# A change to a kernel

A Trainium2 kernel in raw Bass. Each change is traced through the code before it is run; then its result is given, and at the end why.

## The inputs

The reference program's inputs, by name, type and shape:

~~~text
x: float32 [6250, 96]
src: int32 [200000]
dst: int32 [200000]
edge_attr_17: float32 [200000, 17]
edge_attr_32: float32 [200000, 32]
L0_gnn_W: float32 [96, 96]
L0_gnn_b: float32 [96]
L1_gnn_mW1: float32 [128, 96]
L1_gnn_mb1: float32 [96]
L1_gnn_mW2: float32 [96, 96]
L1_gnn_mb2: float32 [96]
L1_gnn_gW1: float32 [128, 96]
L1_gnn_gb1: float32 [96]
L1_gnn_gW2: float32 [96, 1]
L1_gnn_gb2: float32 [1]
L1_gnn_uW1: float32 [192, 96]
L1_gnn_ub1: float32 [96]
L1_gnn_uW2: float32 [96, 96]
L1_gnn_ub2: float32 [96]
L1_gnn_ln_g: float32 [96]
L1_gnn_ln_b: float32 [96]
L2_gnn_W1: float32 [96, 17]
L2_gnn_b1: float32 [96]
L2_gnn_W2: float32 [96, 96]
L2_gnn_b2: float32 [96]
L2_gnn_Ws: float32 [96, 96]
L2_gnn_bs: float32 [96]
L2_gnn_Wn: float32 [96, 96]
L2_gnn_bn: float32 [96]
L3_gnn_W_in: float32 [96, 96]
L3_gnn_b_in: float32 [96]
L3_gnn_gcn_W: float32 [3, 96, 96]
L3_gnn_gcn_b: float32 [3, 96]
L3_gnn_W_out: float32 [96, 96]
L3_gnn_b_out: float32 [96]
~~~

## The kernel

This version passes the check below. Parts that the changes do not touch are left out, as marked.

~~~python
import numpy as np
import concourse.bass as bass
from concourse import mybir
from contextlib import ExitStack
F32 = mybir.dt.float32
I32 = mybir.dt.int32
BF16 = mybir.dt.bfloat16
F16 = mybir.dt.float16
ALU = mybir.AluOpType
ACT = mybir.ActivationFunctionType
AX = mybir.AxisListType
SP, PE, DVE, POOL, ACTE = (mybir.EngineType.SP, mybir.EngineType.PE, mybir.EngineType.DVE,
                           mybir.EngineType.Pool, mybir.EngineType.Activation)
P = 128
N, D, E = 6250, 96, 200000
EA, EB = 32, 17
NB = -(-N // P)
NP = NB * P
FULL = N // P
REST = N - FULL * P
SC = 16
# ... lines 22 to 41 left out
WD = 256
NW = -(-NP // WD)
WB = 5
BUCKETS = NB * NW
NB_BITS = 64
BASE = 0x20000000
GK = 8
LOG_P = 7
PARTS = E // P + BUCKETS
Q2 = -(-PARTS // GK)
T2 = Q2 * GK
HB = 4
# ... lines 54 to 61 stand in the diff
OCN = 8
OC = COLS // OCN
HEAVY = 1024
HV = SN // HEAVY
SB = NB + HV
NC = 3
CB = SB // NC
PANEL_COLS = tuple(min(2 * WD, NP - 2 * k * WD) for k in range(NK))
assert CB * NC == SB and PANEL_COLS[NK - 1] == P
assert TP <= 2 * SN and NK <= 13 and KEYS > E + P and NW <= 1 << WB and COLS % OCN == 0
ZR = 8
GB = 7
# ... lines 74 to 77 left out
        self.sem = ctx.enter_context(nc.semaphore(name))
# ... lines 79 to 83 left out
def turns(eng, stages, n=Q, unroll=GPI):
    def place(i, s, lag):
        q = i * unroll + (s - lag)
        if isinstance(i, int) and not 0 <= q < n:
# ... lines 88 to 98 left out
    with eng.Fori(1, n // unroll) as i:
# ... lines 100 to 102 left out
def wait_past(eng, sem, base, q):
    if isinstance(q, int) and q <= 0:
        return
    eng.wait_ge(sem, base + q)
def graph_kernel(nc, x_in, src_in, dst_in, e17, e32, w):
    out_h = w["out"]
    top = ExitStack()
    with top:
        def sem(name):
            return Signal(top, nc, name)
        def sbuf(name, shape, dt=F32, ctx=top):
            return ctx.enter_context(nc.sbuf_tensor(name, shape, dt))
        pairs_h = nc.dram_tensor("sorted_pairs", (ROWS, 2), I32, kind="Internal").ap()
# ... lines 116 to 123 left out
        ends_h = nc.dram_tensor("panel_ends", (NB, NK), I32, kind="Internal").ap()
        adj_h = nc.dram_tensor("adjacency", (NK * P, SB * 2 * WD), F16, kind="Internal").ap()
# ... lines 126 to 128 left out
        disorder = sbuf("disorder", [1, 1], I32)
        rdeg = sbuf("rdeg", [P, NB])
        dinv = sbuf("dinv", [P, NB])
        iota = sbuf("iota", [P, P])
# ... lines 133 to 140 left out
        zeros = sbuf("zeros", [P, ZR * EA])
# ... lines 142 to 160 left out
        heavy_at = sbuf("heavy_at", [P, HV], I32)
# ... lines 162 to 164 left out
        accT = sbuf("accT", [D + 1, NP], F32, mid)
        tile_col = sbuf("tile_col", [1, T], I32, mid)
        tile_row = sbuf("tile_row", [1, T], I32, mid)
        tile_node = sbuf("tile_node", [P, T], F32, mid)
        src_all = sbuf("src_all", [P, T], I32, mid)
        lane_all = sbuf("lane_all", [P, T], F32, mid)
        loaded = sem("loaded")
        made = sem("made")
# ... lines 173 to 190 left out
        turned_kept = sem("turned_kept")
        product = sem("product")
        product_kept = sem("product_kept")
        hidden = sem("hidden")
        hidden_kept = sem("hidden_kept")
        stage_in = [sem(f"stage_in{k}") for k in range(2)]
        placed = sem("placed")
        scattered = [[sem(f"scattered_{a}{k}") for a in ("pairs", "a", "b")] for k in range(2)]
        scatter_go = sem("scatter_go")
        idx_ready = [sem(f"idx_ready{k}") for k in range(GPI)]
# ... lines 201 to 206 stand in the diff
        fields = sem("fields")
        hot = sem("hot")
        summed = sem("summed")
        added = sem("added")
        attrT = sem("attrT")
        attrT_kept = sem("attrT_kept")
        edge_mm = sem("edge_mm")
        edge_used = sem("edge_used")
        edge_act = sem("edge_act")
        edge_mm2 = sem("edge_mm2")
# ... lines 217 to 242 left out
        emptied = sem("emptied")
        nothing = sem("nothing")
        panel_kept = sem("panel_kept")
# ... lines 246 to 260 left out
        def dyn(start, n):
            return bass.ds(start, n)
        sort_ctx = ExitStack()
        with sort_ctx:
            def tmp(name, shape, dt=F32):
                return sbuf(name, shape, dt, sort_ctx)
            dst_i = tmp("dst_i", [P, COLS], I32)
            src_i = tmp("src_i", [P, COLS], I32)
            pairs = tmp("pairs", [P, COLS, 2], I32)
            next_i = tmp("next_i", [P, 1], I32)
            next_f = tmp("next_f", [P, 1])
            bad = tmp("bad", [P, 1])
            blk_i = tmp("blk_i", [P, COLS], I32)
# ... lines 274 to 286 left out
            tiles_i = tmp("tiles_i", [P, NB], I32)
# ... lines 288 to 300 left out
            HC = SC // 2
            st_a = tmp("st_a", [P, 2, HC, EA])
            st_b = tmp("st_b", [P, 2, HC, EB])
            pair_ring = tmp("pair_ring", [P, 2, HC, 2], I32)
            pos_ring = tmp("pos_ring", [P, 2, HC], I32)
            no_pair = tmp("no_pair", [P, 2], I32)
# ... lines 307 to 311 left out
            with nc.Block("sort") as block:
                @block.sync
                def _(sp):
# ... lines 315 to 326 left out
                    sp.dma_start(attr_a_h[PADDED:ROWS, :], zeros[:, 0:EA]).then_inc(tails.sem, 16)
                    sp.dma_start(attr_b_h[PADDED:ROWS, :], zeros[:, 0:EB]).then_inc(tails.sem, 16)
# ... lines 329 to 364 left out
                def _(g):
                    g.iota(iota[:, :], [[1, P]], base=0, channel_multiplier=0,
                           allow_small_or_imprecise_dtypes=True).then_inc(made.sem, 1)
                    g.iota(tile_no[:, :], [[1, T]], base=0, channel_multiplier=0,
                           allow_small_or_imprecise_dtypes=True).then_inc(made.sem, 1)
                    g.iota(row_f[:, :], [[P, T]], base=0, channel_multiplier=0,
                           allow_small_or_imprecise_dtypes=True).then_inc(made.sem, 1)
                    g.iota(pos[:, :], [[1, COLS]], base=1, channel_multiplier=COLS,
                           allow_small_or_imprecise_dtypes=True).then_inc(made.sem, 1)
                    g.memset(ident[:, :], 0.0).then_inc(made.sem, 1)
                    g.memset(ones_p[:, :], 1.0).then_inc(made.sem, 1)
                    g.memset(before[:, :], 1.0).then_inc(made.sem, 1)
                    g.wait_ge(made.sem, 7)
                    g.affine_select(out=ident[:, :], in_=ident[:, :], compare_op=ALU.not_equal, fill=1.0,
                                    base=0, pattern=[[-1, P]], channel_multiplier=1).then_inc(made.sem, 1)
                    g.affine_select(out=before[:, :], in_=before[:, :], compare_op=ALU.is_gt, fill=0.0,
                                    base=0, pattern=[[1, P]], channel_multiplier=-1).then_inc(made.sem, 1)
                    g.memset(block_w[:, :], float(P)).then_inc(made.sem, 1)
                MADE = 10
                @block.vector
                def _(v):
# ... lines 386 to 411 left out
                    v.wait_ge(made.sem, MADE)
                    n0 = vec.n
                    with v.Fori(0, GS) as i:
                        for k in range(GB):
# ... lines 416 to 418 left out
                            v.tensor_scalar(mask_h[:, k % 3, :], blk_h[:, :], iota[:, dyn(b, 1)], None, ALU.is_equal,
                                            ALU.add, accum_out=count[:, dyn(b, 1)]).then_inc(vec.sem, 1)
# ... lines 421 to 443 left out
                    chain(v, vec, v.tensor_scalar(tile_no[:, :], tile_no[:, :], start_col[:, 0:1], None,
                                                  ALU.is_ge))
                    v.tensor_copy(diag[:, :], diag[:, :]).then_inc(steps_up.sem, 1)
                    v.wait_ge(columns.sem, 1)
                    for c in range(4):
                        cs = slice(c * PC, (c + 1) * PC)
                        chain(v, vec, v.tensor_scalar(tile_node[:, cs], ps[:, 2 + c, 0:PC], -float(P), None, ALU.add))
# ... lines 451 to 455 left out
                    chain(v, vec, v.tensor_scalar(tile_row[:, :], row_f[:, :], float(PADDED), None, ALU.min))
                @block.tensor
                def _(pe):
                    pe.wait_ge(made.sem, MADE)
# ... lines 460 to 474 left out
            def is_unsorted(eng):
                return nc.values_load_multi_w_load_instructions(
                    disorder[0:1, 0:1], [eng], min_val=0, max_val=1,
                    skip_runtime_bounds_check_because="a count of at most one")[1][0] == 1
            with nc.Block("arrange") as block:
# ... lines 480 to 484 left out
                def both(eng, body):
                    for k in range(2):
                        body(0, k)
                    with eng.Fori(1, ST) as i:
# ... lines 489 to 491 left out
                def _(sp):
                    def load(i, k, last):
                        col = i * SC + k * HC
                        for a in (1, 2):
                            wait_past(sp, scattered[k][a].sem, 0, i * (16 * HC))
                        for st, rows, flat in ((st_a, a_rows, e32), (st_b, b_rows, e17)):
                            sp.dma_start(st[0:96, k], rows[0:96, dyn(col, HC), :]).then_inc(stage_in[k].sem, 16)
                            sp.dma_start(st[96:P - 1, k],
                                         rows[96:P - 1, dyn(col, HC), :]).then_inc(stage_in[k].sem, 16)
                            if last:
                                sp.dma_start(st[P - 1:P, k].rearrange("p j c -> p (j c)"),
                                             flat[dyn(col + (P - 1) * COLS, HC), :]
                                             .rearrange("(o j) c -> o (j c)", o=1)).then_inc(stage_in[k].sem, 16)
                            else:
                                sp.sem_inc(stage_in[k].sem, 16)
                    with sp.If(is_unsorted(SP)):
                        load(0, 0, True)
                        load(0, 1, True)
                        with sp.Fori(1, LT) as i:
                            load(i, 0, True)
                            load(i, 1, True)
                        with sp.Fori(LT, ST) as i:
# ... lines 514 to 520 left out
                def _(v):
                    with v.If(is_unsorted(DVE)):
                        n0 = n_if = vec.n
                        with v.Fori(0, NB) as b:
                            v.tensor_scalar(mask[:, :], blk_f[:, :], iota[:, dyn(b, 1)], None,
                                            ALU.is_equal).then_inc(vec.sem, 1)
                            v.wait_ge(vec.sem, n0 + b * 3 + 1)
                            v.tensor_tensor_scan(rank[:, :], ones_c[:, :], mask[:, :], offs[:, dyn(b, 1)],
                                                 ALU.mult, ALU.add).then_inc(vec.sem, 1)
                            v.wait_ge(vec.sem, n0 + b * 3 + 2)
                            v.sem_inc(passed_v.sem, 1)
                            v.copy_predicated(pos[:, :], mask[:, :].bitcast(I32), rank[:, :]).then_inc(vec.sem, 1)
# ... lines 533 to 537 left out
                        def body(i, k):
                            cols = dyn(i * SC + k * HC, HC)
# ... lines 540 to 544 left out
                    with v.Else():
                        v.sem_inc(vec.sem, vec.n - n_if)
                @block.gpsimd
                def _(g):
                    with g.If(is_unsorted(POOL)):
                        def body(i, k):
                            g.wait_ge(placed.sem, i * 2 + k + 1)
                            g.wait_ge(stage_in[k].sem, (i + 1) * 96)
                            g.sem_inc(scatter_go.sem, 1)
                            for j in range(HC):
                                for a, (to, of) in enumerate(((pairs_h, pair_ring), (attr_a_h, st_a),
                                                              (attr_b_h, st_b))):
                                    g.indirect_dma_start(
                                        out=to, out_offset=bass.IndirectOffsetOnAxis(ap=pos_ring[:, k, j:j + 1], axis=0),
                                        in_=of[:, k, j, :], in_offset=None).then_inc(scattered[k][a].sem, 16)
                        both(g, body)
                        for k in range(2):
                            for a in range(3):
# ... lines 563 to 569 stand in the diff
                return sbuf(name, shape, dt, adj_ctx)
            spare = h1[:, :, :].rearrange("p a b -> p (a b)")
# ... lines 572 to 577 stand in the diff
                def stmp(name, shape, dt=F32):
                    return sbuf(name, shape, dt, ctx)
                ends_k = stmp("ends_k", [P, 2, COLS], I32)
                src_k, dst_k = ends_k[:, 0, :], ends_k[:, 1, :]
                work = ends_k[:, :, :].rearrange("p a b -> p (a b)").bitcast(F32)
                src_b = stmp("src_b", [P, COLS], BF16)
                dst_w = stmp("dst_w", [P, COLS], BF16)
                both_keys = stmp("keys", [P, 2 * SN])
                keys = [both_keys[:, k * SN:(k + 1) * SN] for k in range(2)]
                keys_i = [t.bitcast(I32) for t in keys]
                shared = stmp("shared", [P, max(3 * T2, (NB + NW) * OC // 2)])
                onehots = shared[:, 0:(NB + NW) * OC // 2].bitcast(BF16).rearrange("p (a b) -> p a b", b=OC)
                table = shared[:, 0:3 * T2].rearrange("p (t c) -> p t c", c=3)
                part_rows = shared[:, 0:TP].rearrange("p (k e) -> p k e", e=P)
                part_keys = both_keys[:, 0:TP].bitcast(I32)
                part_tile = accT[32:33, 0:TP].bitcast(I32)
                part_at = stmp("part_at", [P, KC], I32)
                run_i = stmp("run_i", [P, 4, HV], I32)
                run_f = stmp("run_f", [P, 3, HV])
                lane_no = stmp("lane_no", [P, 1], I32)
                lane_gray = stmp("lane_gray", [P, 1], I32)
                sign_i = stmp("sign_i", [P, 8], I32)
                sign = stmp("sign", [P, 8])
                before2 = src_all[0:NB, 0:NB].bitcast(F32)
                ones2 = src_all[0:NB, NB:2 * NB].bitcast(F32)
                ones_w = stmp("ones_w", [NB, NW])
                row_no = stmp("row_no", [NB, 2])
                cnt = stmp("cnt", [NB, NW])
                til_i = stmp("til_i", [NB, NW], I32)
                til = stmp("til", [NB, NW])
                first_i = stmp("first_i", [NB, NW], I32)
                totals = stmp("totals", [NB, 2])
                prefix = stmp("prefix", [NB, 4])
                cnt_end = stmp("cnt_end", [NB, NW])
                til_end = stmp("til_end", [NB, NW])
                til_place = stmp("til_place", [NB, NW + 1])
# ... lines 614 to 620 stand in the diff
                ps_p = ctx.enter_context(nc.psum_tensor("ps_prefix", [P, 512], F32))
                block = ctx.enter_context(nc.Block("keys"))
                m0, v0 = MADE, vec.n
                @block.gpsimd
                def _(g):
# ... lines 626 to 636 stand in the diff
                    g.wait_ge(starts_go.sem, 1)
                    for w_no in range(NW + 1):
                        g.indirect_dma_start(
                            out=starts_h, out_offset=bass.IndirectOffsetOnAxis(ap=put_at[:, w_no:w_no + 1], axis=0),
                            in_=info[:, w_no, :], in_offset=None).then_inc(starts_put.sem, 16)
                    g.wait_ge(keys_out.sem, 16)
                    g.wait_ge(part_at_in.sem, 16)
                    for k in range(KC):
                        g.indirect_dma_start(
                            out=part_rows[:, k, :], out_offset=None, in_=keys_h,
                            in_offset=bass.IndirectOffsetOnAxis(ap=part_at[:, k:k + 1], axis=0))\
                            .then_inc(part_in[k // 4].sem, 16)
                def step(v, ins):
                    ins.then_inc(sorted_step.sem, 1)
                    sorted_step.n += 1
                def settle(v):
                    v.wait_ge(sorted_step.sem, sorted_step.n)
                def link(v, ins):
                    step(v, ins)
                    settle(v)
                def pair_up(v, cur, group, low, alternate):
# ... lines 658 to 671 left out
                    for a, b, small, large, down in cut:
                        if down:
                            small, large = large, small
                        step(v, v.tensor_tensor(small, a, b, ALU.min))
                        step(v, v.tensor_tensor(large, a, b, ALU.max))
# ... lines 677 to 681 left out
                def count_chunk(v, c):
# ... lines 683 to 685 left out
                    for k in range(NB):
                        v.tensor_scalar(onehots[:, k, :], src_b[:, cols], float(k), None, ALU.is_equal)
                    for k in range(NW):
                        last = v.tensor_scalar(onehots[:, NB + k, :], dst_w[:, cols], float(k), None, ALU.is_equal)
                    last.then_inc(onehot_ready.sem, 1)
                def place_buckets(v):
                    v.wait_ge(onehot_used.sem, OCN)
                    def rank_by_block(size, end, k):
# ... lines 694 to 697 left out
                        link(v, v.tensor_tensor_scan(end[:, :], ones_w[:, :], size[:, :], prefix[:, 2 * k:2 * k + 1],
                                                     ALU.mult, ALU.add))
                    step(v, v.memset(ones_w[:, :], 1.0))
                    link(v, v.tensor_copy(cnt[:, :], ps_c[0:NB, 0:NW]))
                    rank_by_block(cnt, cnt_end, 0)
                    step(v, v.tensor_scalar(til[:, :], cnt_end[:, :], -1.0, 0.0, ALU.add, ALU.max))
                    link(v, v.tensor_tensor(cnt[:, :], cnt_end[:, :], cnt[:, :], ALU.subtract))
                    step(v, v.tensor_copy(til_i[:, :], til[:, :]))
                    link(v, v.tensor_copy(first_i[:, :], cnt[:, :]))
                    step(v, v.tensor_scalar(til_i[:, :], til_i[:, :], LOG_P, None, ALU.logical_shift_right))
                    link(v, v.tensor_scalar(first_i[:, :], first_i[:, :], LOG_P, None, ALU.logical_shift_right))
                    step(v, v.tensor_copy(til[:, :], til_i[:, :]))
                    link(v, v.tensor_copy(cnt[:, :], first_i[:, :]))
                    link(v, v.tensor_tensor(til[:, :], til[:, :], cnt[:, :], ALU.subtract))
                    link(v, v.tensor_scalar(til[:, :], til[:, :], 1.0, 1.0, ALU.add, ALU.max))
                    rank_by_block(til, til_end, 1)
                    step(v, v.tensor_copy(end_i[:, 0:NW // 2], til_end[:, 1:NW:2]))
# ... lines 715 to 721 stand in the diff
                    step(v, v.tensor_tensor(til_place[:, 0:NW], til_end[:, :], til[:, :], ALU.subtract))
                    link(v, v.tensor_tensor(til_place[:, NW:NW + 1], prefix[:, 3:4], row_no[:, 0:1], ALU.add))
                    place_panels(v)
                    v.tensor_copy(put_at[:, :], til_place[:, :]).then_inc(starts_go.sem, 1)
                def place_panels(v):
# ... lines 727 to 744 stand in the diff
                    keep = bucket
                    link(v, v.tensor_scalar(keep, table[:, :, 0], 0.0, None, ALU.is_equal))
                    link(v, v.tensor_tensor(work[:, 0:T2], keep, table[:, :, 0], ALU.add))
                    link(v, v.tensor_tensor_scan(spare[:, 0:T2], keep, work[:, 0:T2], 0.0, ALU.mult, ALU.add))
                    step(v, v.memset(part_tile[:, T2:TP], 0))
                    v.tensor_scalar(part_tile[:, 0:T2], spare[32:33, 0:T2], -1.0, float(KEYS // P - 1),
                                    ALU.add, ALU.min).then_inc(part_tile_in.sem, 1)
                    to, count = part_to[:, 0, :], part_to[:, 1, :]
                    packed = work[0:1, 0:T2]
                    link(v, v.tensor_tensor_scan(packed, keep[0:1], table[0:1, :, 2], 0.0, ALU.mult, ALU.add))
                    link(v, v.tensor_copy(to, packed))
                    link(v, v.tensor_scalar(count, to, 12, None, ALU.logical_shift_right))
                    step(v, v.tensor_scalar(to, to, 4095, None, ALU.bitwise_and))
                    v.wait_ge(part_tile_in.sem, 1)
                    link(v, v.tensor_tensor_scan(spare[:, 0:T2], keep, table[:, :, 1], 0.0, ALU.mult, ALU.add))
                    step(v, v.memset(part_bucket[:, T2:TP], 0.0))
                    link(v, v.tensor_scalar(bucket, spare[:, 0:T2], float(-P), None, ALU.mult))
                def take_heavy(v, cur):
# ... lines 763 to 766 left out
                    step(v, v.tensor_scalar(real, first, 1.0, None, ALU.is_lt))
                    link(v, v.tensor_tensor(same, first, last, ALU.is_equal))
                    step(v, v.tensor_scalar(run_i[:, 0, :], bits, 13, (NB_BITS - 1) * P, ALU.logical_shift_right,
                                            ALU.bitwise_and))
                    step(v, v.tensor_scalar(run_i[:, 1, :], bits, 8, P - 1, ALU.logical_shift_right, ALU.bitwise_and))
                    step(v, v.tensor_scalar(run_i[:, 2, :], bits, 7, ((1 << WB) - 1) * WD, ALU.logical_shift_right,
                                            ALU.bitwise_and))
                    step(v, v.tensor_scalar(run_i[:, 3, :], bits, WD - 1, None, ALU.bitwise_and))
                    link(v, v.tensor_tensor(same, same, real, ALU.mult))
                    step(v, v.tensor_tensor(run_i[:, 0, :], run_i[:, 0, :], run_i[:, 1, :], ALU.bitwise_or))
                    step(v, v.tensor_tensor(run_i[:, 2, :], run_i[:, 2, :], run_i[:, 3, :], ALU.bitwise_or))
                    step(v, v.tensor_scalar(heavy_w[:, :], same, float(HEAVY), None, ALU.mult))
                    link(v, v.tensor_scalar(other, same, -1.0, 1.0, ALU.mult, ALU.add))
                    step(v, v.tensor_copy(heavy_to[:, :], run_i[:, 2, :]))
                    step(v, v.tensor_copy(real, run_i[:, 0, :]))
                    for k in range(HV):
                        step(v, v.tensor_scalar(runs[:, k, :], runs[:, k, :], other[:, k:k + 1], same[:, k:k + 1],
                                                ALU.mult, ALU.add))
                    settle(v)
                    link(v, v.tensor_tensor(real, real, same, ALU.mult))
# ... lines 787 to 789 left out
                def _(v):
                    chain(v, vec, v.memset(src_k[96:P, LAST:COLS], 2 * NP))
                    chain(v, vec, v.memset(dst_k[96:P, LAST:COLS], 0))
                    v.wait_ge(made.sem, m0 + ADJ_MADE)
                    link(v, v.tensor_scalar(lane_gray[:, :], lane_no[:, :], 1, None, ALU.logical_shift_right))
                    link(v, v.tensor_tensor(lane_gray[:, :], lane_gray[:, :], lane_no[:, :], ALU.bitwise_xor))
                    step(v, v.tensor_scalar(sign_i[:, 0:1], lane_no[:, :], 1, None, ALU.bitwise_and))
                    for k in range(7):
                        step(v, v.tensor_scalar(sign_i[:, k + 1:k + 2], lane_gray[:, :], k, 1,
                                                ALU.logical_shift_right, ALU.bitwise_and))
                    settle(v)
                    link(v, v.tensor_scalar(sign[:, :], sign_i[:, :], -2.0, 1.0, ALU.mult, ALU.add))
                    step(v, v.memset(keys[0][:, COLS:SN], 1.0))
# ... lines 803 to 805 left out
                    step(v, v.tensor_copy(src_b[:, :], piece))
                    link(v, v.tensor_scalar(key, piece, 20, None, ALU.logical_shift_left))
                    link(v, v.tensor_scalar(piece, src_k, P - 1, 8, ALU.bitwise_and, ALU.logical_shift_left))
                    link(v, v.tensor_tensor(key, key, piece, ALU.bitwise_or))
                    link(v, v.tensor_scalar(piece, dst_k, 8, None, ALU.logical_shift_right))
                    step(v, v.tensor_copy(dst_w[:, :], piece))
                    link(v, v.tensor_scalar(src_k, piece, 15, None, ALU.logical_shift_left))
                    link(v, v.tensor_tensor(key, key, src_k, ALU.bitwise_or))
                    link(v, v.tensor_scalar(piece, dst_k, WD - 1, BASE, ALU.bitwise_and, ALU.bitwise_or))
                    link(v, v.tensor_tensor(key, key, piece, ALU.bitwise_or))
# ... lines 816 to 823 left out
                    for k in range(LOG_SN, LOG_SN + 8):
                        flip = k - LOG_SN
                        settle(v)
                        step(v, v.tensor_scalar(keys[cur][:, :], keys[cur][:, :], sign[:, flip:flip + 1], None, ALU.mult))
# ... lines 828 to 841 left out
                    piece_i = piece.bitcast(I32)
                    link(v, v.tensor_scalar(piece_i, part_keys, 8, 0xFFFFF, ALU.logical_shift_right, ALU.bitwise_and))
                    step(v, v.tensor_scalar(part_keys, part_keys, WD - 1, None, ALU.bitwise_and))
                    link(v, v.tensor_copy(piece, piece_i))
                    step(v, v.tensor_tensor(lanes[:, 0, :], piece, part_bucket[:, :], ALU.add))
                    link(v, v.tensor_copy(lanes[:, 1, :], part_keys))
                @block.sync
                def _(sp):
# ... lines 850 to 856 left out
                    sp.dma_start(starts_h.rearrange("(p j) c -> p (j c)", p=P),
                                 zeros[:, 0:TT * 3 // P]).then_inc(starts_zero.sem, 16)
# ... lines 859 to 862 left out
                    sp.wait_ge(starts_put.sem, 16 * (NW + 1))
                    sp.dma_start(table.rearrange("p t c -> p (t c)"),
                                 starts_h[0:T2, :].rearrange("(o t) c -> o (t c)", o=1)
                                 .to_broadcast([P, 3 * T2])).then_inc(starts_in.sem, 16)
                    with sp.If(is_unsorted(SP)):
                        sp.sem_inc(copied.sem, 16 * COPIES)
                    with sp.Else():
                        for to, of, c in ((attr_a_h, e32, EA), (attr_b_h, e17, EB)):
# ... lines 871 to 875 left out
                            sp.dma_start(to[E:PADDED, :].rearrange("(p j) c -> p (j c)", j=ZR),
                                         zeros[0:(PADDED - E) // ZR, 0:ZR * c]).then_inc(copied.sem, 16)
# ... lines 878 to 885 left out
                def _(pe):
                    def count(c):
                        pe.wait_ge(onehot_ready.sem, c + 1)
                        for k in range(OC):
                            last = pe.matmul(ps_c[0:NB, 0:NW], onehots[:, 0:NB, k], onehots[:, NB:NB + NW, k],
# ... lines 891 to 915 left out
                def _(a):
                    for n, (at, cur) in enumerate(turns_at):
                        for b in range(4):
                            a.wait_ge(sort_turned.sem, 4 * n + b + 1)
                            a.activation(keys[1 - cur][:, b * 512:(b + 1) * 512], ps_t[:, b, :],
                                         ACT.Copy).then_inc(sort_kept.sem, 1)
                    by_k = part_keys.bitcast(F32).rearrange("p (t n) -> p n t", n=KC)
                    for n in range(0, KC, 4):
                        a.wait_ge(part_turned.sem, n // 4 + 1)
                        a.activation(by_k[:, n:n + 4, :], ps_t[:, n // 4 % 4, :].rearrange("p (k t) -> p k t", t=P),
                                     ACT.Copy).then_inc(part_kept.sem, 1)
            with ExitStack() as ctx:
                def btmp(name, shape, dt=F32):
                    return sbuf(name, shape, dt, ctx)
                src_hot = btmp("src_hot", [P, HB, GK // HK, P, HK], BF16)
                dst_hot = btmp("dst_hot", [P, HB, GK // HK, WD, HK], BF16)
                panels = btmp("panels", [P, NK, 2 * WD], F16)
                target = btmp("target", [P, 2 * WD])
                heavy_cell = btmp("heavy_cell", [P, NK, HV, 2 * WD], F16)
                ps_b = ctx.enter_context(nc.psum_tensor("ps_blocks", [P, BANKS * 2 * WD], F32))
                block = ctx.enter_context(nc.Block("adjacency"))
                no_lanes = btmp("no_lanes", [P, 2 * WD], BF16)
# ... lines 938 to 940 left out
                def _(v):
                    v.memset(no_lanes[:, :], 0.0).then_inc(nothing.sem, 1)
                    def hots(q, turn, r):
                        past(v, block_mm, (q - (HB - 1)) * GK)
                        v.sem_inc(passed_v.sem, 1)
                        for n in range(GK // HK):
                            lane = [lanes[:, k, dyn(q * GK + n * HK, HK)].unsqueeze(1) for k in range(2)]
                            v.tensor_tensor(src_hot[:, r, n, :, :], iota_h[:, 0:P, :],
                                            lane[0].to_broadcast([P, P, HK]), ALU.is_equal)
                            v.tensor_tensor(dst_hot[:, r, n, :, :], iota_h[:, :, :],
                                            lane[1].to_broadcast([P, WD, HK]), ALU.is_equal).then_inc(ends_hot.sem, 1)
                    turns(v, [(hots, 0)], Q2, HB)
                @block.tensor
                def _(pe):
                    pe.wait_ge(nothing.sem, 1)
                    for b in range(BANKS):
# ... lines 957 to 970 stand in the diff
                                      start=False, stop=True, skip_group_check=True).then_inc(block_mm.sem, 1)
# ... lines 972 to 991 stand in the diff
                @block.gpsimd
                def _(g):
                    g.iota(target[:, :], [[1, 2 * WD]], base=0, channel_multiplier=0,
                           allow_small_or_imprecise_dtypes=True).then_inc(made.sem, 1)
                    g.wait_ge(made.sem, MADE + ADJ_MADE + 1)
                    for k in range(NK):
                        for n in range(HV):
                            last = g.tensor_scalar(heavy_cell[:, k, n, 0:PANEL_COLS[k]], target[:, 0:PANEL_COLS[k]],
                                                   heavy_to[:, n:n + 1], float(-2 * WD * k), ALU.subtract, ALU.is_equal)
                        last.then_inc(heavy_cells.sem, 1)
                    for k in range(NK):
                        cols = PANEL_COLS[k]
# ... lines 1004 to 1009 stand in the diff
                    def send(i):
                        for k in range(NK):
                            sp.wait_ge(panel_kept.sem, i * NK + k + 1)
                            sp.sem_inc(sent.sem, 1)
                            sp.dma_start(adj_h[k * P:(k + 1) * P, dyn(i * PANEL_COLS[k], PANEL_COLS[k])],
                                         panels[:, k, 0:PANEL_COLS[k]]).then_inc(panel_out[k].sem, 16)
                    send(0)
                    with sp.Fori(1, NB) as i:
                        send(i)
                    for k in range(NK):
# ... lines 1020 to 1022 left out
        def spread(t, s):
            return t[:, step_of(s)].unsqueeze(2).to_broadcast([P, GB, D])
        def norm_steps(block, src, dst, sq, finish):
            c0, q0 = centred.n, squared.n
            @block.vector
            def _(v):
                def sums(s):
                    b = step_of(s)
                    chain(v, vec, v.reduce_sum(s_sum[:, b], src[:, b, :], AX.X))
                    chain(v, vec, v.tensor_scalar(s_sum[:, b], s_sum[:, b], 1.0 / D, None, ALU.mult))
# ... lines 1033 to 1044 left out
                chain(v, variance, v.tensor_scalar(s_var[:, :], s_var[:, :], 1.0 / D, EPS, ALU.mult, ALU.add))
# ... lines 1046 to 1068 left out
        def keep_turned(a, ps, dstT, s):
            a.activation(dstT[0:D, s * GB * P:(s + 1) * GB * P],
                         ps[0:D, s % 2, :, :, :].rearrange("p a b c -> p (a b c)")[:, 0:GB * P],
                         ACT.Copy).then_inc(turned_kept.sem, 1)
        def norm_relu(table, turned_to=None, ones=(), clear=True):
            with nc.psum_tensor(nc_name("psT"), [P, 2, 2, 4, P], F32) as ps, nc.Block() as block, \
                    nc.sbuf_tensor(nc_name("sq"), [P, NB, D], F32) as sq:
                n0, t0, k0 = normed.n, turned.n, turned_kept.n
                def finish(v, s):
                    b = step_of(s)
                    v.scalar_tensor_tensor(out=h[:, b, :], in0=h[:, b, :], scalar=0.0, in1=spread(s_rstd, s),
                                           op0=ALU.max, op1=ALU.mult).then_inc(normed.sem, 1)
# ... lines 1081 to 1085 left out
                def _(g):
                    for k, t in enumerate(ones):
                        if k:
                            g.wait_ge(made.sem, made.n + k)
                        g.memset(t, 1.0).then_inc(made.sem, 1)
                    if clear and ones:
                        g.wait_ge(made.sem, made.n + len(ones))
                    if clear:
                        g.memset(accT[:, :], 0.0).then_inc(made.sem, 1)
                made.n += len(ones) + (1 if clear else 0)
# ... lines 1096 to 1141 left out
        def multiply_panels(pe, ring, nodes, width, ps, turn, need, after):
            def panel(k, blocks):
                cols = blocks * P
                for c in range(NC):
                    pe.wait_ge(adj_in[c].sem, (k + (turn * NK + 1)) * 16)
                    pe.sem_inc(passed_t.sem, 1)
                    if isinstance(k, int) and k == 0 and need[c]:
                        pe.wait_ge(rows_split.sem, need[c])
                    for pair in range(0, blocks, 2):
                        of_pair = range(pair, min(pair + 2, blocks))
                        if c == 0:
                            if turn or not isinstance(k, int) or k > 0:
                                pe.wait_ge(pair_kept[pair // 2].sem, k + turn * (NK - pair // 2))
                                pe.sem_inc(passed_t.sem, 1)
# ... lines 1156 to 1243 left out
        def graph_layers():
            cur = h
            with ExitStack() as ctx:
# ... lines 1247 to 1299 left out
                def _(pe):
                    def turn_panel(layer, n, blocks):
                        pe.wait_ge(updated[0].sem, n + 1)
                        pe.sem_inc(passed_t.sem, 1)
                        if blocks > 2:
                            pe.wait_ge(updated[1].sem, n + 1 - layer)
                            pe.sem_inc(passed_t.sem, 1)
                        wait_past(pe, curT_kept.sem, 0, n)
                        pe.sem_inc(passed_t.sem, 1)
# ... lines 1309 to 1311 left out
                    def weights(n, blocks, wt, rows):
                        pe.wait_ge(curT_kept.sem, n + 1)
                        pe.sem_inc(passed_t.sem, 1)
                        wait_past(pe, next_kept.sem, 0, n)
                        pe.sem_inc(passed_t.sem, 1)
# ... lines 1317 to 1340 left out
                def _(a):
                    for n in range(LAYERS * NK):
# ... lines 1343 to 1348 left out
                        a.activation(curT[0:D, 0:cols], psT[0:D, 0:cols], ACT.Copy).then_inc(curT_kept.sem, 1)
# ... lines 1350 to 1406 left out
        def transpose_nodes(src, dstT):
            with nc.psum_tensor(nc_name("psT"), [P, 2, 2, 4, P], F32) as ps, nc.Block() as block:
# ... lines 1409 to 1422 left out
        def node_product(terms, width, reader):
            pitch = 256 if width > P else P
            banks = -(-GB * pitch // 512)
# ... lines 1426 to 1443 left out
        def edge_pass(kind, table, width):
            first = kind == "gated"
            ctx = ExitStack()
            with ctx:
                def tmp(name, shape, dt=F32):
                    return sbuf(nc_name(name), shape, dt, ctx)
                def psum(name, shape):
                    return ctx.enter_context(nc.psum_tensor(nc_name(name), shape, F32))
# ... lines 1452 to 1471 left out
                base = {s: s.n for s in (idx_ready + attr_ready + gathered + [gather_go, fields, src_kept, hot, summed, added,
# ... lines 1473 to 1476 left out
                def past(eng, sig, q):
                    wait_past(eng, sig.sem, base[sig], q)
                @block.sync
                def _(sp):
                    if first:
                        sp.wait_ge(copied.sem, 16 * COPIES)
                    def rows_of(q):
                        return nc.values_load_multi_w_load_instructions(
                            tile_row[0:1, dyn(q * G, G)], [SP], min_val=0, max_val=PADDED,
                            skip_runtime_bounds_check_because="clamped to the last tile's row")[1]
# ... lines 1487 to 1506 left out
                def _(g):
                    if kind == "filter":
                        g.memset(attr_ring[:, :, :, EB:KB], 1.0).then_inc(made.sem, 1)
                    if kind == "gated":
                        g.memset(act_ring[:, :, :, 0, D:D + 1], 1.0).then_inc(made.sem, 1)
                    if kind == "filter":
                        g.wait_ge(made.sem, made.n + 1)
                        g.memset(hid[D:D + 1, :, :], 1.0).then_inc(made.sem, 1)
                    def gather(q, turn, r):
                        g.wait_ge(idx_ready[r].sem, base[idx_ready[r]] + (turn + 1) * (16 * (G if first else 1)))
                        g.sem_inc(gather_go.sem, 1)
# ... lines 1518 to 1524 left out
                def rows_in(eng, turn, r):
                    eng.wait_ge(gathered[r].sem, base[gathered[r]] + (turn + 1) * (16 * G))
                def hots_and_adds(v, with_hots, with_adds):
                    if with_adds:
                        qa, _, ra = with_adds
                        cols = nc.values_load_multi_w_load_instructions(
                            tile_col[0:1, dyn(qa * G, G)], [DVE], min_val=0, max_val=(NB - 1) * P,
                            skip_runtime_bounds_check_because="columns of the blocks, at most the last block's")[1]
                        past(v, summed, qa + 1)
                    if with_hots:
                        q, turn, r = with_hots
                        if first:
                            v.wait_ge(idx_ready[r].sem, base[idx_ready[r]] + (turn + 1) * (16 * G))
# ... lines 1538 to 1565 left out
                def transposes(pe, q, turn, r, kk):
                    pe.wait_ge(attr_ready[r].sem, base[attr_ready[r]] + (turn + 1) * (16 * G))
                    past(pe, attrT_kept, q - 1)
                    pe.sem_inc(passed_t.sem, 1)
# ... lines 1570 to 1573 left out
                def keep_attrT(a, q, turn, r, kk, free):
                    past(a, attrT, q + 1)
                    past(a, free, q - 1)
                    a.activation(aT[:, r % 2, :], ps_t[0:kk, r % 2, :], ACT.Copy).then_inc(attrT_kept.sem, 1)
                if kind == "gated":
                    @block.tensor
                    def _(pe):
                        pe.wait_ge(made.sem, made.n)
# ... lines 1582 to 1593 left out
                    def _(a):
# ... lines 1595 to 1603 left out
                        def keep(q, turn, r):
                            a.wait_ge(idx_ready[r].sem, base[idx_ready[r]] + (turn + 1) * (16 * G))
                            a.activation(src_all[:, dyn(q * G, G)], idx_ring[:, r, :, 0],
                                         ACT.Copy).then_inc(src_kept.sem, 1)
                        turns(a, [(tanh, 3), (gelu, 2), (keep, 0)])
                    @block.vector
                    def _(v):
                        def turn_attrs(q, turn, r):
                            v.wait_ge(attr_ready[r].sem, base[attr_ready[r]] + (turn + 1) * (16 * G))
                            past(v, edge_mm, q - 1)
                            v.sem_inc(passed_v.sem, 1)
                            v.transpose(aT[:, r % 2, :], attr_ring[:, r, :, :].rearrange("p c f -> p (c f)"))\
                                .then_inc(attrT_kept.sem, 1)
                        def combine(q, turn, r):
# ... lines 1618 to 1620 left out
                            for c in range(2):
                                last = v.tensor_tensor(
# ... lines 1623 to 1639 left out
                if kind == "filter":
                    @block.tensor
                    def _(pe):
                        pe.wait_ge(made.sem, made.n)
# ... lines 1644 to 1665 left out
                    def _(v):
                        def times(q, turn, r):
# ... lines 1668 to 1670 left out
                            v.tensor_tensor(msg[:, r % 3, :, :], ps_w[:, r % 2, :, 0:D], rows[:, r, :, :],
                                            ALU.mult).then_inc(edge_used.sem, 1)
# ... lines 1673 to 1692 left out
        made.n = MADE + ADJ_MADE + 1
# ... lines 1694 to 1720 left out
        def keep_wide(block, ps, p0):
            s0, k0 = stored.n, product_kept.n
            @block.scalar
            def _(a):
                for s in range(GS):
# ... lines 1726 to 1728 left out
                    a.activation(wide[:, s % 2, :, :], ps[:, s % 2, 0:GB, 0:2 * D],
                                 ACT.Copy).then_inc(product_kept.sem, 1)
# ... lines 1731 to 1741 left out
        with nc.psum_tensor("ps_agg", [P, 2, 512], F32) as ps_a, nc.psum_tensor("ps_hid", [P, 2, 512], F32) as ps_b, \
                nc.psum_tensor("ps_upd", [P, 2, 8, P], F32) as ps_c, nc.Block() as block:
# ... lines 1744 to 1851 left out
~~~

## The check

Each version is built for the chip and then run in the instruction-level simulator with its race detector on. The run must end, and the outputs must be finite and agree with the reference within bounds. A version can fail by a data race, a semaphore race, a deadlock, NaN or inf, wrong values, a read of memory that it has not written, or a refusal by the build. The simulator fills memory that was never written with NaN and refuses most reads of bytes that still belong to an earlier tile.

## Change 1, to the kernel above

~~~diff
--- before.py
+++ after.py
@@ -54,8 +54,7 @@
 HK = 4
 NK = -(-NW // 2)
 PANELS = NB * NK
-PANEL_BANK = tuple(k if k < 7 else k - 7 for k in range(NK))
-BANKS = 7
+BANKS = 8
 TT = -(-(T2 + 64) // P) * P
 KC = -(-T2 // (4 * P)) * 4
 TP = KC * P
@@ -201,6 +200,7 @@
         attr_ready = [sem(f"attr_ready{k}") for k in range(GPI)]
         gather_go = sem("gather_go")
         passed_t = sem("passed_t")
+        passed_g = sem("passed_g")
         passed_v = sem("passed_v")
         gathered = [sem(f"gathered{k}") for k in range(GPI)]
         src_kept = sem("src_kept")
@@ -563,7 +563,7 @@
                                 g.wait_ge(scattered[k][a].sem, ALL)
                     with g.Else():
                         g.sem_inc(scatter_go.sem, 1)
-        ADJ_MADE = 6
+        ADJ_MADE = 7
         adj_ctx = ExitStack()
         with adj_ctx:
             def tmp(name, shape, dt=F32):
@@ -572,6 +572,7 @@
             part_bucket = tmp("part_bucket", [P, TP])
             part_to = accT[0:1, 0:2 * T2].bitcast(I32).rearrange("p (c t) -> p c t", c=2)
             panel_end = accT[64:65, 0:PANELS].bitcast(I32)
+            panel_col = accT[96:97, 0:(PANELS // BANKS + 1) * BANKS].bitcast(I32)
             lanes = tmp("lanes", [P, 2, TP], BF16)
             iota_h = tmp("iota_h", [P, WD, HK], BF16)
             with ExitStack() as ctx:
@@ -614,7 +615,7 @@
                 put_at = stmp("put_at", [NB, NW + 1], I32)
                 info = stmp("info", [NB, NW + 1, 3])
                 panel_i = stmp("panel_i", [NB, 2, NW], I32)
-                panel_f = stmp("panel_f", [NB, 2, NW])
+                panel_f = stmp("panel_f", [NB, 1, NW])
                 end_i = stmp("end_i", [NB, NK], I32)
                 ps_t = ctx.enter_context(nc.psum_tensor("ps_keys", [P, 4, 512], F32))
                 ps_c = ctx.enter_context(nc.psum_tensor("ps_counts", [P, 512], F32))
@@ -626,11 +627,13 @@
                     g.iota(lane_no[:, :], [[0, 1]], base=0, channel_multiplier=1).then_inc(made.sem, 1)
                     g.iota(iota_h[:, :, :], [[1, WD], [0, HK]], base=0, channel_multiplier=0,
                            allow_small_or_imprecise_dtypes=True).then_inc(made.sem, 1)
+                    g.iota(panel_col, [[0, PANELS // BANKS + 1], [2 * WD, BANKS]], base=0, channel_multiplier=0)\
+                        .then_inc(made.sem, 1)
                     g.memset(ones2[:, :], 1.0).then_inc(made.sem, 1)
                     g.memset(before2[:, :], 1.0).then_inc(made.sem, 1)
                     g.iota(row_no[:, 0:1], [[0, 1]], base=0, channel_multiplier=1,
                            allow_small_or_imprecise_dtypes=True).then_inc(made.sem, 1)
-                    g.wait_ge(made.sem, m0 + 5)
+                    g.wait_ge(made.sem, m0 + 6)
                     g.affine_select(out=before2[:, :], in_=before2[:, :], compare_op=ALU.is_gt, fill=0.0,
                                     base=0, pattern=[[1, NB]], channel_multiplier=-1).then_inc(made.sem, 1)
                     g.wait_ge(starts_zero.sem, 16)
@@ -715,7 +718,7 @@
                     v.tensor_copy(end_i[:, NW // 2:NK], til_end[:, NW - 1:NW]).then_inc(ends_out.sem, 1)
                     step(v, v.memset(info[:, NW, 0:1], 1.0))
                     step(v, v.memset(info[:, NW, 1:2], float(NB << WB)))
-                    step(v, v.memset(info[:, NW, 2:3], float((PANELS + 2) << 12)))
+                    step(v, v.memset(info[:, NW, 2:3], float((PANELS + 1 << 12) + PANELS % BANKS * 2 * WD)))
                     link(v, v.tensor_scalar(row_no[:, 1:2], row_no[:, 0:1], float(1 << WB), None, ALU.mult))
                     step(v, v.tensor_scalar(info[:, 0:NW, 0], cnt[:, :], 1.0, None, ALU.add))
                     step(v, v.tensor_scalar(info[:, 0:NW, 1], iota[0:NB, 0:NW], row_no[:, 1:2], None, ALU.add))
@@ -727,18 +730,16 @@
                     of_window, panel = panel_i[:, 0, :], panel_i[:, 1, :]
                     link(v, v.tensor_copy(of_window, iota[0:NB, 0:NW]))
                     link(v, v.tensor_scalar(panel, of_window, 1, None, ALU.logical_shift_right))
-                    step(v, v.tensor_scalar(of_window, of_window, 1, 8, ALU.bitwise_and, ALU.logical_shift_left))
-                    link(v, v.tensor_copy(panel_f[:, 1, :], panel))
-                    step(v, v.tensor_copy(panel_f[:, 0, :], of_window))
-                    link(v, v.tensor_scalar(row_no[:, 1:2], row_no[:, 0:1], float(NK), 2.0, ALU.mult, ALU.add))
-                    link(v, v.tensor_scalar(til[:, :], panel_f[:, 1, :], row_no[:, 1:2], None, ALU.add))
-                    link(v, v.scalar_tensor_tensor(out=panel_f[:, 0, :], in0=panel_f[:, 1, :], scalar=512.0,
-                                                   in1=panel_f[:, 0, :], op0=ALU.mult, op1=ALU.add))
-                    link(v, v.tensor_scalar(panel_f[:, 1, :], panel_f[:, 1, :], float(BANKS), -512.0 * BANKS,
-                                            ALU.is_ge, ALU.mult))
-                    link(v, v.tensor_tensor(panel_f[:, 0, :], panel_f[:, 0, :], panel_f[:, 1, :], ALU.add))
-                    link(v, v.scalar_tensor_tensor(out=info[:, 0:NW, 2], in0=til[:, :], scalar=4096.0,
-                                                   in1=panel_f[:, 0, :], op0=ALU.mult, op1=ALU.add))
+                    step(v, v.tensor_scalar(of_window, of_window, 1, LOG_P + 1, ALU.bitwise_and, ALU.logical_shift_left))
+                    link(v, v.tensor_copy(til[:, :], panel))
+                    link(v, v.tensor_scalar(row_no[:, 1:2], row_no[:, 0:1], float(NK), None, ALU.mult))
+                    link(v, v.tensor_scalar(til[:, :], til[:, :], row_no[:, 1:2], None, ALU.add))
+                    link(v, v.tensor_copy(panel, til[:, :]))
+                    link(v, v.tensor_scalar(panel, panel, BANKS - 1, LOG_P + 2, ALU.bitwise_and, ALU.logical_shift_left))
+                    link(v, v.tensor_tensor(panel, panel, of_window, ALU.bitwise_or))
+                    link(v, v.tensor_copy(panel_f[:, 0, :], panel))
+                    link(v, v.tensor_scalar(til[:, :], til[:, :], 1.0, 4096.0, ALU.add, ALU.mult))
+                    link(v, v.tensor_tensor(info[:, 0:NW, 2], til[:, :], panel_f[:, 0, :], ALU.add))
                 def describe_tiles(v):
                     v.wait_ge(starts_in.sem, 16)
                     bucket = part_bucket[:, 0:T2]
@@ -957,14 +958,15 @@
                         pe.matmul(ps_b[:, b * 2 * WD:(b + 1) * 2 * WD], no_lanes[:, 0:P], no_lanes[:, :],
                                   start=True, stop=True).then_inc(emptied.sem, 1)
                     def count(q, turn, r):
-                        panels_out = pe.value_load(part_to[0:1, 1, dyn(q * GK + GK - 1, 1)], min_val=2, max_val=PANELS + 2)
-                        pe.wait_ge(emptied.sem, panels_out)
-                        pe.sem_inc(passed_t.sem, 1)
                         at = nc.values_load_multi_w_load_instructions(
                             part_to[0:1, 0, dyn(q * GK, GK)], [PE], min_val=0, max_val=BANKS * 2 * WD - WD,
                             skip_runtime_bounds_check_because="a window's columns in one of the banks")[1]
                         for j in range(GK):
                             if j % HK == 0:
+                                empty = pe.value_load(part_to[0:1, 1, dyn(q * GK + j + HK - 1, 1)], min_val=1,
+                                                      max_val=PANELS + 1)
+                                pe.wait_ge(emptied.sem, empty)
+                                pe.sem_inc(passed_t.sem, 1)
                                 past(pe, ends_hot, q * (GK // HK) + j // HK + 1)
                             pe.matmul(ps_b[:, dyn(at[j], WD)], src_hot[:, r, j // HK, :, j % HK],
                                       dst_hot[:, r, j // HK, :, j % HK],
@@ -972,20 +974,17 @@
                     turns(pe, [(count, 0)], Q2, HB)
                 @block.scalar
                 def _(a):
-                    none = zeros[:, 0:1].to_broadcast([P, 2 * WD])
                     def take(i):
                         for k in range(NK):
                             end = a.value_load(panel_end[0:1, dyn(i * NK + k, 1)], min_val=1, max_val=T2)
                             a.wait_ge(block_mm.sem, end)
                             if not isinstance(i, int):
                                 a.wait_ge(panel_out[k].sem, i * 16)
-                            bank = PANEL_BANK[k] * 2 * WD
-                            a.activation(panels[:, k, 0:PANEL_COLS[k]], ps_b[:, bank:bank + PANEL_COLS[k]],
+                            col = nc.values_load_multi_w_load_instructions(
+                                panel_col[0:1, dyn(i * NK + k, 1)], [ACTE], min_val=0, max_val=(BANKS - 1) * 2 * WD,
+                                skip_runtime_bounds_check_because="the banks in turn")[1]
+                            a.activation(panels[:, k, 0:PANEL_COLS[k]], ps_b[:, dyn(col[0], PANEL_COLS[k])],
                                          ACT.Copy).then_inc(panel_kept.sem, 1)
-                            if k > 0 or not isinstance(i, int):
-                                old = PANEL_BANK[k - 1] * 2 * WD
-                                a.wait_ge(panel_kept.sem, i * NK + k)
-                                a.activation(ps_b[:, old:old + 2 * WD], none, ACT.Copy).then_inc(emptied.sem, 1)
                     take(0)
                     with a.Fori(1, NB) as i:
                         take(i)
@@ -1004,6 +1003,17 @@
                         g.wait_ge(heavy_cells.sem, k + 1)
                         g.dma_start(adj_h[k * P:(k + 1) * P, NB * cols:SB * cols].rearrange("p (n c) -> p n c", n=HV),
                                     heavy_cell[:, k, :, 0:cols]).then_inc(heavy_out.sem, 16)
+                    def clear(i):
+                        for k in range(NK):
+                            g.wait_ge(panel_kept.sem, i * NK + k + 1)
+                            g.sem_inc(passed_g.sem, 1)
+                            col = nc.values_load_multi_w_load_instructions(
+                                panel_col[0:1, dyn(i * NK + k, 1)], [POOL], min_val=0, max_val=(BANKS - 1) * 2 * WD,
+                                skip_runtime_bounds_check_because="the banks in turn")[1]
+                            g.memset(ps_b[:, dyn(col[0], 2 * WD)], 0.0).then_inc(emptied.sem, 1)
+                    clear(0)
+                    with g.Fori(1, NB) as i:
+                        clear(i)
                     g.wait_ge(heavy_out.sem, 16 * NK)
                 @block.sync
                 def _(sp):
~~~

### Trace

1. The diff, hunk by hunk.
 - Constants: `PANEL_BANK` is removed and `BANKS` goes from 7 to 8.
 - Semaphores: `passed_g` is added.
 - `ADJ_MADE` goes from 6 to 7.
 - `panel_col` is added: int32, on partition 96 of `accT`.
 - `panel_f` shrinks to [NB, 1, NW].
 - Block "keys", gpsimd: one iota is added for `panel_col`, and the wait becomes `m0 + 6`.
 - The sentinel in `info[:, NW, 2:3]` changes.
 - `place_panels`: the bank now comes from the global panel number modulo 8.
 - Tensor `count`: the wait on `emptied` moves into the loop, once per `HK` tiles.
 - Scalar `take`: the column is loaded from `panel_col`. The zeroing of `ps_b` through ACT and its `panel_kept` wait are removed.
 - Gpsimd, block "adjacency": `clear(i)` is added, with a memset of a bank of `ps_b` that increments `emptied`.

2. Sizes. N = 6250 gives NB = 49 and NP = 6272. NW = 25 and NK = 13, so PANELS = 637. PARTS = 1562 + 1225 = 2787, so Q2 = 349 and T2 = 2792. PANELS // BANKS = 79, remainder 5.

3. PSUM space. `ps_b` is [P, 8 * 512] in F32, 16384 bytes per partition, which is exactly all 8 banks. `ps_t`, `ps_c` and `ps_p` belong to the earlier `ctx`, which is left before `ps_b` is entered. Does any other PSUM tensor stay open around it? None printed does. The omitted lines 116 to 164 could hold one, and they are not guessed at.

4. `panel_col`. The slice is `accT[96:97, 0:640]`. `accT` has D + 1 = 97 partitions, so partition 96 exists, and 640 is below 6272. The iota pattern `[[0, 80], [512, 8]]` yields 640 elements, equal to the slice, with values 0, 512, ..., 3584 repeated. `part_to` is on partition 0, `part_tile` on 32 and `panel_end` on 64, so the rows are disjoint. The iota writes it in block "keys", and ACT and POOL read it in the next block. The highest index read is 48*13 + 12 = 636, which has been written.

5. The `made` count. The increments are `lane_no`, `iota_h`, `panel_col`, `ones2`, `before2` and `row_no`: six. `g.wait_ge(made.sem, m0 + 6)` therefore covers `before2` before `affine_select` reads it. The select is the seventh, matching `ADJ_MADE = 7`. The later `MADE + ADJ_MADE + 1` includes the `target` iota. The count agrees.

6. `place_panels` arithmetic. `panel` = w >> 1, from 0 to 12. `row_no[:, 1:2]` = 13 * row, and `til` = 13 * row + panel, up to 636. It is copied to the integer tensor, masked with 7 and shifted left by 9, at most 3584. OR with `of_window` (0 or 256) gives at most 3840, below 4096, so it does not spill into the count. (636 + 1) * 4096 + 3840 is about 2.6 million, below 2^24, hence exact in fp32. The sentinel `PANELS + 1 << 12` groups as (637 + 1) << 12, plus 5 * 512 = 2560. Since 637 mod 8 = 5, the bank agrees.

7. Order within `place_panels`. Does the overwrite of `til` race with the earlier read by `til_place`? The `link` on `til_place[:, NW:NW + 1]` settles every earlier step first. The step that writes `of_window` is settled by the next link, before the OR reads it. `row_no[:, 1:2]` is rewritten only after links have settled its readers. Every remaining use of `panel_f` in the changed lines is index 0, so the smaller shape holds.

8. The `emptied` protocol. PE raises it to 8 with one zero matmul per bank. Clears come in panel order, so after the clear of panel p - 8 the value is 8 + (p - 7) = p + 1. Panel p waits for p + 1.
 - First: panel 0 waits for 1, the zero matmul of bank 0.
 - Panel 8 waits for 9, the clear of panel 0, same bank.
 - Middle: panel 300 waits for 301, the clear of panel 292; both are bank 4.
 - Last: panel 636 waits for 637, the clear of 628; both are bank 4.
 - Sentinel: 638, the clear of 629, bank 5.
 The bounds `min_val=1, max_val=PANELS + 1` fit.

9. Is there a cycle? The wait before four tiles uses the fourth tile's count. Each bucket owns at least one tile, so four consecutive tiles cover at most four windows, hence at most three or four panels. The clear required is eight panels behind the fourth tile's panel, so it precedes the first tile's panel and depends on no tile of this group. ACT waits for `block_mm`, POOL waits for `panel_kept`, PE waits for `emptied`. No cycle arises from these counts.

10. The removed ACT instructions. The wait `a.wait_ge(panel_kept.sem, i * NK + k)` protected the ACT zeroing of the bank of the panel before. The new zeroing waits with `g.wait_ge(panel_kept.sem, i * NK + k + 1)`, after the read of the same panel. ACT's next read is of another bank. Next, `ps_b[:, dyn(col[0], PANEL_COLS[k])]` uses at most 512 columns from a multiple of 512, so it stays in one bank. ACT is allowed to read PSUM.

11. The new clearing instruction: `g.memset(ps_b[:, dyn(col[0], 2 * WD)], 0.0)`. The engine is GpSimd, from `@block.gpsimd`. `ps_b` comes from `nc.psum_tensor("ps_blocks", ...)`, so the destination is PSUM. Is that legal? The Trainium skill, under "PSUM — Partial Sum Buffer", says GpSimd can neither read nor write PSUM, that it has no PSUM port, and that an op of it with a PSUM operand is refused by the back end's verifier. Its "GPSIMD Engine Reference" likewise lists PSUM access as none.

12. Could something reroute the memset or spare it? The kernel is raw and names the engine `g`, so no scheduler picks another. The offset is held in a register, but the memory space belongs to the tensor, not to the offset. A rule tied to static addresses would not apply, since this one forbids the operand's space for the engine. The instruction is emitted unconditionally, 13 times in `clear(0)` and 13 times in the `Fori` body.

13. The remaining POOL neighbours. `clear` comes after the heavy cell work, which waits only on `made` and on its own `heavy_cells`. `passed_g` has no visible waiter and serves as a marker. No further fault appears there.

14. Weighing. The bank arithmetic, semaphore counts, bounds and order in steps 4 to 10 hold. The GpSimd memset into PSUM is illegal on every schedule and is met while the kernel is built, before any timing or value matters. The forecast is a refusal by the build over that operand.

Verdict before the run: the build refuses it (chance of passing: 3 in 100).

### Result

The version was refused by the build.

~~~text
ValueError: I-6315 (InstMemset): outs[0], tensor 'ps_blocks', is in PSUM, which the Pool engine (nc.gpsimd) cannot read or write, and the compiler refuses it. Issue this instruction on nc.vector or nc.scalar, or give it a tensor in SBUF
  line 1859, in kernel: graph_kernel(nc, aps["x"], aps["src"], aps["dst"], aps["edge_attr_17"], aps["edge_attr_32"], aps)
  line 991, in graph_kernel: @block.gpsimd
  line 1014, in _: clear(0)
  line 1013, in clear: g.memset(ps_b[:, dyn(col[0], 2 * WD)], 0.0).then_inc(emptied.sem, 1)
~~~

## Trying a fix

Step 11 found it: I-6315 is the memset of `clear`, whose output `ps_blocks` is `ps_b` in PSUM, out of the Pool engine's reach. The zeroing can go to ScalarE or VectorE. ACT fits because it reads each panel and holds `col`; VectorE's `hots` waits on PE.

~~~diff
--- before.py
+++ after.py
@@ -201,5 +201,4 @@
         gather_go = sem("gather_go")
         passed_t = sem("passed_t")
-        passed_g = sem("passed_g")
         passed_v = sem("passed_v")
         gathered = [sem(f"gathered{k}") for k in range(GPI)]
@@ -975,4 +974,5 @@
                 @block.scalar
                 def _(a):
+                    none = zeros[:, 0:1].to_broadcast([P, 2 * WD])
                     def take(i):
                         for k in range(NK):
@@ -986,4 +986,6 @@
                             a.activation(panels[:, k, 0:PANEL_COLS[k]], ps_b[:, dyn(col[0], PANEL_COLS[k])],
                                          ACT.Copy).then_inc(panel_kept.sem, 1)
+                            a.wait_ge(panel_kept.sem, i * NK + k + 1)
+                            a.activation(ps_b[:, dyn(col[0], 2 * WD)], none, ACT.Copy).then_inc(emptied.sem, 1)
                     take(0)
                     with a.Fori(1, NB) as i:
@@ -1004,15 +1006,4 @@
                         g.dma_start(adj_h[k * P:(k + 1) * P, NB * cols:SB * cols].rearrange("p (n c) -> p n c", n=HV),
                                     heavy_cell[:, k, :, 0:cols]).then_inc(heavy_out.sem, 16)
-                    def clear(i):
-                        for k in range(NK):
-                            g.wait_ge(panel_kept.sem, i * NK + k + 1)
-                            g.sem_inc(passed_g.sem, 1)
-                            col = nc.values_load_multi_w_load_instructions(
-                                panel_col[0:1, dyn(i * NK + k, 1)], [POOL], min_val=0, max_val=(BANKS - 1) * 2 * WD,
-                                skip_runtime_bounds_check_because="the banks in turn")[1]
-                            g.memset(ps_b[:, dyn(col[0], 2 * WD)], 0.0).then_inc(emptied.sem, 1)
-                    clear(0)
-                    with g.Fori(1, NB) as i:
-                        clear(i)
                     g.wait_ge(heavy_out.sem, 16 * NK)
                 @block.sync
~~~

ACT may write F32 to PSUM, and the wait for `i * NK + k + 1` puts each zeroing after the read of its bank. Clears stay in panel order, one per panel, so panel p still finds p + 1 in `emptied`. No register load is added. The risks are faults the refusal hid: eight full banks, the moved `emptied` wait with its loads on PE, and `panel_col` on partition 96. The counts favour a pass. Chance of passing: 80 in 100.

The patched version failed with a data race.

~~~text
RaceCondition: Serialization hazard (Pool instruction with Q7 core 6 writing SBUF partitions 96-111 then Pool instruction with Q7 core 0 writing SBUF partitions 96-111): the earlier instruction is Pool instruction #17 and engine Pool is only synchronized with Pool instructions through #15 when the current instruction issues; two Q7 cores both reading, or both writing, the same 16 SBUF partitions at the same time can corrupt data and hang the Pool engine (seen on trn2 hardware). Make the Pool engine wait for the earlier instruction's completion before it issues the current one.
Earlier instruction:
I-956 :  PL Iota out=[dt.bfloat16@iota_h_set:[[1024, 128], [1, 1024]]] pattern=[[1, 256], [0, 4]] base=0 channel_multiplier=0  update:S[made]++1
Current instruction:
[cut]
~~~

### A second try, on top of the first

The build now passes the clears: the PSUM fault is gone, and one that it hid shows. I-956 is the iota of `iota_h`, Pool instruction #17, on all 128 partitions, so core 6 writes partitions 96-111. The current instruction is cut, but the iota of `panel_col` comes next and starts at partition 96. Cores count from that start, so core 0 writes 96-111. Pool is synchronized only through #15, and the first printed wait, `m0 + 6`, comes later. The change set this off by adding that iota. Pool must wait for both earlier iotas: `lane_no` and `iota_h` raise `made` to `m0 + 2`. Moving the iota below the wait for `m0 + 6` would also change that count. `ones2`, `before2` and `row_no` start at partition 0 and stay below 49, so they need nothing.

~~~diff
--- before.py
+++ after.py
@@ -627,4 +627,5 @@
                     g.iota(iota_h[:, :, :], [[1, WD], [0, HK]], base=0, channel_multiplier=0,
                            allow_small_or_imprecise_dtypes=True).then_inc(made.sem, 1)
+                    g.wait_ge(made.sem, m0 + 2)
                     g.iota(panel_col, [[0, PANELS // BANKS + 1], [2 * WD, BANKS]], base=0, channel_multiplier=0)\
                         .then_inc(made.sem, 1)
~~~

With the wait, both full-height iotas have completed before core 0 starts on partitions 96-111, and the wait for `m0 + 6` covers `panel_col` before later Pool work. Only two increments precede the new wait in this block, every other follows it, so no count moves and nothing can block. The adjacency block has not been reached by a run yet: its PE loads, the `emptied` counts and the ACT clears carry the remaining risk. Chance of passing: 82 in 100.

The patched version passed the check.

The pass confirms both repairs together in the simulator; the patched version was not run on a chip. The patch cures both faults. The wait is for the two iotas whose core 6 shares partitions 96-111 with core 0 of the new one; it also holds `ones2`, `before2` and `row_no` behind those two, which they do not need. It gives up the change's move of the clearing to Pool: ACT clears again and waits for its own read first. It also gives up the overlap of the `panel_col` iota with the two before it. The wait for `m0 + 2` was tested only together with the ACT clears.

## Why change 1 failed

The first fault is decided by the memory of the tensor. The Trainium skill's page "PSUM — Partial Sum Buffer" says that GpSimd can neither read nor write PSUM, and the build holds a kernel to it whatever the column value or the semaphore counts. Before the change ScalarE, which may write PSUM in fp32, zeroed each bank, behind a wait on `panel_kept` for the read of it.

The second fault has its own rule. In a Pool compute instruction the Q7 cores are counted from the operand's start partition, and consecutive Pool instructions are no barrier between cores. Two different cores may therefore work on the same 16 partitions at once unless Pool waits for the earlier instruction to complete. Before the change the printed Pool compute outputs of this block all started at partition 0, so each core kept to its own partitions. The added iota was the first there to start elsewhere.

On a chip. The build refuses this version, so no program exists and nothing reaches a chip.

The trace in hindsight. The forecast was right about the build. Step 11 decided it, by setting the engine of the memset against the memory of `ps_b`; step 12 rightly added that a register-held offset changes nothing.

The review of `panel_col` fell short. Step 4 checked its size, values and row, and step 5 the count of `made`, but neither asked which Q7 core writes partition 96 while an earlier iota may still run. Step 14's statement that the order in steps 4 to 10 holds therefore went too far, as the second run showed.

Step 3 left open whether an unseen PSUM tensor crowds out eight banks; the patched version keeps `BANKS = 8` and passes, which settles it. The `panel_col` slice, the `place_panels` arithmetic and PE's `emptied` waits also stay unchanged in the patched version. POOL's own ordering through `clear` was never run.

To carry over. When a change moves the clearing of a matmul accumulator from one engine to another, look up where the tensor was allocated and whether the new engine can reach that memory at all, before checking the semaphores. GpSimd cannot read or write a `psum_tensor`, whatever its offset. When it adds a Pool compute instruction whose operand starts at another partition than those of Pool instructions that may run beside it, before or after, also check whether different Q7 cores get the same 16 partitions.
